# A change to a kernel

A Trainium2 kernel in raw Bass. Each change is traced through the code before it is run; then its result is given, and at the end why.

## The inputs

From the reference program:

~~~python
kernel_name = 'mk_adaln_attn_ffn_d1_seqx_r2_8c72aa'
~~~

The reference program's inputs, by name, type and shape:

~~~text
x: float32 [2, 2048, 512]
cond_1024: float32 [2, 512]
L0_cond_conv_b: float32 [512]
L0_cond_Wp: float32 [512, 128]
L0_cond_bp: float32 [128]
L0_cond_Ws: float32 [512, 64]
L0_cond_bs: float32 [64]
L0_cond_A_log: float32 [64]
L0_cond_dt_log: float32 [64]
L0_cond_Wo: float32 [64, 512]
L0_cond_bo: float32 [512]
L0_attn_ln_g: float32 [512]
L0_attn_ln_b: float32 [512]
L0_attn_W_in: float32 [512, 2048]
L0_attn_conv_w: float32 [1024, 1, 4]
L0_attn_conv_b: float32 [1024]
L0_attn_W_b: float32 [1024, 16]
L0_attn_W_c: float32 [1024, 16]
L0_attn_W_delta: float32 [1024, 1024]
L0_attn_b_delta: float32 [1024]
L0_attn_log_A: float32 [1024, 16]
L0_attn_Dp: float32 [1024]
L0_attn_W_out: float32 [1024, 512]
L0_cond2_base_layer: float32 [512, 512]
L0_cond2_w1: float32 [512, 512]
L0_cond2_b1: float32 [512]
L0_cond2_w2: float32 [512, 8192]
L0_cond2_b2: float32 [8192]
L0_cond2_ln_g: float32 [512]
L0_cond2_ln_b: float32 [512]
L0_ffn_w1: float32 [2048, 512]
L0_ffn_b1: float32 [2048]
L0_ffn_w2: float32 [512, 2048]
L0_ffn_b2: float32 [512]
~~~

## The kernel

This version passes the check below. Parts that the changes do not touch are left out, as marked.

~~~python
from contextlib import ExitStack
import concourse.bass as bass
from concourse import mybir
ALU = mybir.AluOpType
ACT = mybir.ActivationFunctionType
F32 = mybir.dt.float32
BF16 = mybir.dt.bfloat16
AX = mybir.AxisListType
P = 128
B, L, D = 2, 2048, 512
T = 256
NBLK = B * L // T
NT = T // P
KD = D // P
N0 = 64
DI = 1024
ND = DI // P
NS = 16
G = 4
NG = NS // G
NQ = ND * NG
RING = 4
# ... lines 23 to 28 stand in the diff
V_TAP, V_CONVB, V_BP, V_BS, V_ALOG, V_DTLOG = 0, 8, 12, 13, 14, 15
# ... lines 30 to 36 stand in the diff
TURN = ["GT0", "GT1", "GT2"]
def jobs_of(k, bank):
    return [j for j in BANK if BANK[j] == bank and (k >= 1 or j not in BACK) and (0 <= k < NBLK or j not in TURN)
            and (k < NBLK - 1 or j in BACK + TURN)]
def jobs_before(job, k):
    bank = BANK[job]
    if isinstance(k, int):
        return sum(len(jobs_of(i, bank)) for i in range(-1, k)) + jobs_of(k, bank).index(job)
    mine = jobs_of(1, bank)
    first = len(jobs_of(-1, bank)) + len(jobs_of(0, bank))
    return len(mine) * k + (first - len(mine) + mine.index(job))
def wait(eng, sem, value):
    if isinstance(value, int) and value <= 0:
        return
    eng.wait_ge(sem, value)
def scan_phase(nc, V, big, s_big, vec, xT_in, w_p, w_s, w_o, w_in, w_bc, w_delta, w_out, f_w1, f_w2, c2_w1, c2_w2,
               lr_dram, x2_dram):
    ctx = ExitStack()
    with ctx:
        def sb(name, shape, dt=F32):
            return ctx.enter_context(nc.sbuf_tensor(name, shape, dt))
        def pb(name, shape, dt=F32):
            return ctx.enter_context(nc.psum_tensor(name, shape, dt))
        def sem(name):
            return ctx.enter_context(nc.semaphore(name))
# ... lines 62 to 64 left out
        Wo = sb("Wo", [N0 + 1, D])
        Win = big[0][:, :].rearrange("p (k c) -> p k c", k=KD)
        Wbc = sb("Wbc", [P, ND, 2 * NS])
        Wd = big[1][:, :].rearrange("p (k c) -> p k c", k=ND)
        Wout = sb("Wout", [P, ND, D])
        nA = sb("nA", [P, ND, NS])
        ident = sb("ident", [P, P])
        half = sb("half", [P, NT + G])
        sc0 = sb("sc0", [P, 8])
        xT = sb("xT", [P, KD, T + 1])
# ... lines 75 to 94 stand in the diff
        Bbc = sb("Bbc", [P, NS, T])
        Cbc = sb("Cbc", [P, NS, T])
        ring = sb("ring", [P, RING, G, T])
        Wp = ring[:, 0, 0:2, :].rearrange("p a (b c) -> p (a b) c", c=2 * N0)
        carry = sb("carry", [P, 2, ND, NS])
        xdp = sb("xdp", [P, 2, T])
        gbuf = sb("gbuf", [P, 2, NT, P])
        x2row = sb("x2row", [P, D])
        chunk = [v.rearrange("p (k c) -> p k c", k=KD) for v in (
            delta[:, 0, :, :].rearrange("p a b -> p (a b)"), zs[:, 0, :, :].rearrange("p a b -> p (a b)"),
            xb[:, 0, :, :].rearrange("p a b -> p (a b)"))]
        wfree = Wtap[:, :, :, :].rearrange("p a b c -> p (a b c)")
        ct = wfree[:, 0:6 * KD].rearrange("p (i d b) -> p i d b", i=3, b=2)
# ... lines 108 to 119 stand in the diff
        s_w = [sem(f"s_w{i}") for i in range(8)]
        s_xload = sem("s_xload")
        s_ident = sem("s_ident")
        s_zero = sem("s_zero")
# ... lines 124 to 126 left out
        full = [sem(f"bank_full{i}") for i in range(2)]
        free = [sem(f"bank_free{i}") for i in range(2)]
        s_e0 = sem("s_e0")
        s_tanh = sem("s_tanh")
        s_l0 = sem("s_l0")
        s_c0 = sem("s_c0")
# ... lines 133 to 147 stand in the diff
        s_bl = [sem(f"s_bl{g}") for g in range(NG)]
        s_cl = [sem(f"s_cl{g}") for g in range(NG)]
        s_dexp = sem("s_dexp")
        s_dmin = sem("s_dmin")
        s_dln = sem("s_dln")
        s_delta = sem("s_delta")
# ... lines 154 to 183 left out
        def delta_ready(eng, k, dt):
            eng.wait_ge(s_delta, 4 * k + dt // 2 + 1)
        LATE = 2
        def row_slot(c):
            return 10 + c * 22 // (NCH - LATE)
        @block.sync
        def _(sp):
# ... lines 191 to 198 stand in the diff
            sp.dma_start(Wout[:, :, :], w_out).then_inc(s_w[6], 16)
# ... lines 200 to 205 stand in the diff
                    sp.wait_ge(s_gate, ND * k)
                    sp.dma_start(chunk[1], c2_w2[0]).then_inc(s_chunk[0], 16)
                    sp.wait_ge(full[BANK["DL3"]], jobs_before("DL3", k - 1) + 1)
                    for i, w in enumerate((f_w1, f_w2)):
                        sp.dma_start(big[i][:, :], w).then_inc(s_big[i], 16)
                if back:
                    for tt in range(NT):
                        sp.wait_ge(free[BANK[f"WOUT{tt}"]], jobs_before(f"WOUT{tt}", k) + 1)
                        sp.dma_start(x2_dram[bass.ds(k - 1, 1), tt].rearrange("a p d -> (a p) d"),
                                     x2row[:, :]).then_inc(s_st[tt], 16)
                if last:
                    def keep_row(c):
                        sp.wait_ge(s_rowcp, c + 1)
                        sp.dma_start(lr_dram[c], xw[:, c % 2, :]).then_inc(s_rowst[c % 2], 16)
                    for c in range(1, NCH):
                        if c == 1:
                            sp.wait_ge(full[BANK["WOUT1"]], jobs_before("WOUT1", k) + 1)
# ... lines 223 to 232 left out
                if front:
                    bpar = 1 - par
                    sp.wait_ge(free[BANK["BC"]], jobs_before("BC", k) + 1)
                    sp.dma_start(bc_dram[bpar], bcs[:, :]).then_inc(s_bcw, 16)
                    sp.wait_ge(s_bcw, 16 * n + 16)
                    def bload(g):
                        if scan:
                            sp.wait_ge(s_bx, NQ * n - NG + g + 1)
                        sp.dma_start(Bbc[:, G * g:G * g + G, :],
                                     bc_dram[bpar:bpar + 1, G * g:G * g + G, :].to_broadcast([P, G, T]))\
                            .then_inc(s_bl[g], 16)
                    def cload(g):
                        if scan:
                            sp.wait_ge(s_hc, NQ * n - NG + g + 1)
# ... lines 247 to 258 stand in the diff
                step(2 * i + 1, 1, True, True, True)
                step(2 * i + 2, 0, True, True, True)
            step(NBLK - 3, 1, True, True, True)
            step(NBLK - 2, 0, True, True, True)
            step(NBLK - 1, 1, False, True, True)
            step(NBLK, 0, False, True, False)
            sp.wait_ge(s_st[0], 16 * NBLK)
            sp.wait_ge(s_st[1], 16 * NBLK + 16)
        @block.gpsimd
        def _(pool):
            nc.gpsimd.memset(ident[:, :], 1.0).then_inc(s_zero, 1)
            nc.gpsimd.memset(half[:, 0:NT], -0.5).then_inc(s_zero, 1)
            nc.gpsimd.memset(half[:, NT:NT + G], 1.0).then_inc(s_zero, 1)
# ... lines 272 to 285 stand in the diff
                    dt, g = q // NG, q % NG
                    if front and q == 8:
                        rstd(k + 1)
                    if isinstance(k, int) and k == NBLK - 1:
                        if q == 0:
                            pool.wait_ge(full[BANK["PRJ"]], jobs_before("PRJ", k - 1) + 1)
# ... lines 292 to 316 left out
        def _(act):
# ... lines 318 to 323 left out
            def step(k, par, front, back, scan):
                n, fp = k + 1, 1 - par
                def take(job, step_of=k):
                    act.wait_ge(full[BANK[job]], jobs_before(job, step_of) + 1)
                    return work[BANK[job]]
                def prj():
# ... lines 330 to 332 left out
                    nc.scalar.activation(e0[:, :], ps[0:N0, 0:T], ACT.Exp, bias=sc0[0:N0, 4:5]).then_inc(s_e0, 1)
                    wait(act, s_c0, 6 * n)
                    nc.scalar.activation(c0[:, :], ps[N0:P, 0:T], ACT.Tanh, bias=sc0[N0:P, 4:5]).then_inc(s_tanh, 1)
                def prj_ln():
                    act.wait_ge(s_c0, 6 * n + 1)
                    nc.scalar.activation(e0[:, :], e0[:, :], ACT.Ln, bias=1.0).then_inc(s_l0, 1)
                def wout(tt):
                    job = f"WOUT{tt}"
                    ps = take(job)
                    if tt:
                        act.wait_ge(s_st[0], 16 * k)
# ... lines 344 to 367 stand in the diff
                        wait(act, s_gate, ND * k)
                    nc.scalar.activation(zs[:, fp, j // 2, 512 * (j % 2):512 * (j % 2) + 512], ps[:, :], ACT.Copy)\
# ... lines 370 to 387 stand in the diff
                def zsilu():
                    for j in range(NT * DI // 512):
                        act.wait_ge(free[BANK[f"Z{j}"]], jobs_before(f"Z{j}", k) + 1)
                    for tt in range(NT):
                        v = zs[:, fp, tt, :]
                        r = nc.scalar.activation(v, v, ACT.Silu)
                    r.then_inc(s_zs, 1)
                def bc():
                    ps = take("BC")
                    wait(act, s_bcw, 16 * n)
                    nc.scalar.activation(bcs[:, :], ps[0:2 * NS, 0:T], ACT.Copy).then_inc(free[BANK["BC"]], 1)
                def dexp(j, late):
# ... lines 400 to 403 left out
                    for m in range(2):
                        mt = 2 * j + m
                        bias = V[:, V_BD + mt:V_BD + mt + 1]
                        nc.scalar.activation(lnbuf[:, j % 2, T * m:T * m + T], ps[:, T * m:T * m + T], ACT.Exp,
                                             bias=bias).then_inc(s_dexp, 1)
# ... lines 409 to 414 left out
                def gT(pair, gp):
                    ps = take(f"GT{pair}")
                    nc.scalar.activation(xb[:, gp, 2 * pair:2 * pair + 2, :],
                                         ps[:, :].rearrange("p (m t) -> p m t", m=2), ACT.Copy)\
                        .then_inc(free[BANK[f"GT{pair}"]], 1)
                def gelu():
                    act.wait_ge(s_h, 1)
                    for m in range(KD):
                        r = nc.scalar.activation(hT[:, m, :], work[0][:, 8 + 2 * m:8 + 2 * m + 2], ACT.Gelu,
                                                 bias=V[:, V_C2B1 + m:V_C2B1 + m + 1])
                    r.then_inc(s_hT, 1)
                def rowcopy(c):
                    act.wait_ge(s_row, c + 1)
                    if c < 2:
                        act.wait_ge(s_delta, 4 * NBLK)
# ... lines 430 to 437 stand in the diff
                             27: [lambda: dexp(1, False)], 28: [lambda: dln(1, False), lambda: zcopy(3)],
# ... lines 439 to 447 stand in the diff
                        job()
                    for job in (next_plan.get(q, []) if front else []):
                        job()
                    if scan and q in turned:
                        gT(turned[q], par)
                    if isinstance(k, int) and k == NBLK - 1:
# ... lines 454 to 469 left out
                    for i in range(G):
                        s = G * g + i
                        r = nc.scalar.activation(a_ps[q % 2][:, i, :], delta[:, par, dt, :], ACT.Exp,
                                                 scale=nA[:, dt, s:s + 1])
# ... lines 474 to 476 left out
        def _(dve):
# ... lines 478 to 486 left out
            dve.tensor_scalar(sc0[0:N0, 3:4], sc0[0:N0, 2:3], 1.0, None, ALU.add).then_inc(s_setD, 1)
            dve.wait_ge(s_ident, 1)
            dve.tensor_scalar(nA[:, :, :], nA[:, :, :], -1.0, None, ALU.mult).then_inc(s_setD, 1)
            dve.wait_ge(s_w[0], 16)
            for tap in range(2):
                for d in range(KD):
# ... lines 493 to 498 stand in the diff
                n, fp = k + 1, 1 - par
                def gates0():
                    dve.wait_ge(s_e0, n + 1)
                    dve.tensor_scalar(e0[:, :], e0[:, :], CAP, None, ALU.min).then_inc(s_c0, 1)
                def scan0():
                    base = 6 * n
                    ps = work[BANK["PRJ"]]
                    dve.wait_ge(s_l0, n + 1)
                    dve.scalar_tensor_tensor(e0[:, :], ps[0:N0, 0:T], sc0[0:N0, 4:5], e0[:, :],
                                             ALU.add, ALU.max).then_inc(s_c0, 1)
                    dve.wait_ge(s_c0, base + 2)
                    dve.scalar_tensor_tensor(st0[:, :], ps[0:N0, T:2 * T], V[0:N0, V_BS:V_BS + 1], e0[:, :],
                                             ALU.add, ALU.mult).then_inc(free[BANK["PRJ"]], 1)
                    dve.wait_ge(free[BANK["PRJ"]], jobs_before("PRJ", k) + 1)
                    dve.tensor_tensor_scan(st0[:, :], sc0[0:N0, 3:4].to_broadcast([N0, T]), st0[:, :], carry0[:, fp:fp + 1],
                                           ALU.mult, ALU.add).then_inc(s_c0, 1)
                    dve.wait_ge(s_tanh, n + 1)
                    dve.wait_ge(s_c0, base + 3)
                    dve.tensor_copy(carry0[:, fp:fp + 1], st0[:, T - 1:T]).then_inc(s_c0, 1)
                    dve.scalar_tensor_tensor(y0[0:N0, :], st0[:, :], sc0[0:N0, 1:2], c0[:, :],
                                             ALU.mult, ALU.mult).then_inc(s_c0, 1)
                def keep_y0():
# ... lines 521 to 563 stand in the diff
                def dmax(j, late):
                    dve.wait_ge(free[BANK[f"DL{j}"]], jobs_before(f"DL{j}", k - 1 if late else k) + 1)
                    dve.wait_ge(s_dln, 4 * (k if late else n) + j + 1)
                    d = delta[:, par if late else fp, 2 * j:2 * j + 2, :].rearrange("p a b -> p (a b)")
                    dve.tensor_tensor(d, d, lnbuf[:, j % 2, :], ALU.max).then_inc(s_delta, 1)
                def gate(dt, kk, gp):
                    dve.wait_ge(s_tr, NQ * kk + NG * dt + NG)
                    dve.wait_ge(s_zs, kk + 1)
                    if dt % 2 == 0 and (dt > 0 or back):
                        last = f"GT{(dt // 2 - 1) % (ND // 2)}"
                        dve.wait_ge(full[BANK[last]], jobs_before(last, k) + 1)
                    dve.tensor_tensor(gbuf[:, dt % 2, :, :], yT_ps[:, :, :], zs[:, gp, :, P * dt:P * dt + P],
                                      ALU.mult).then_inc(s_gate, 1)
# ... lines 577 to 599 left out
                def bx(q):
# ... lines 601 to 610 left out
                    dve.tensor_tensor(ring[:, q % RING, :, :],
                                      u_ps.rearrange("p (a t) -> p a t", a=1).to_broadcast([P, G, T]),
                                      Bbc[:, G * g:G * g + G, :], ALU.mult).then_inc(s_bx, 1)
                def scans(q):
# ... lines 615 to 617 left out
                    for i in range(G):
                        s = G * g + i
                        r = dve.tensor_tensor_scan(ring[:, q % RING, i, :], a_ps[q % 2][:, i, :],
# ... lines 621 to 634 stand in the diff
                        job()
                    if isinstance(k, int) and k == NBLK - 1 and q in (3, 5, 7):
                        cond_norm((q - 3) // 2)
# ... lines 638 to 650 left out
        def _(pe):
            pe.wait_ge(s_w[0], 16)
            pe.wait_ge(s_vec, 16)
            for d in range(KD):
# ... lines 655 to 662 stand in the diff
                    if isinstance(k, int) and k == -1:
                        pe.wait_ge(s_w[i], 16)
                def give(job):
                    wait(pe, free[BANK[job]], jobs_before(job, k))
                    return work[BANK[job]]
                def prj(part):
# ... lines 669 to 671 left out
                    if part == 0:
                        give("PRJ")
                        pe.wait_ge(s_xload, 16 * n + 16)
# ... lines 675 to 679 left out
                    else:
                        for d in range(KD):
                            r = pe.matmul(ps[0:N0, T:2 * T], Ws[:, d, :], xT[:, d, 1:T + 1],
                                          start=(d == 0), stop=(d == KD - 1))
                        r.then_inc(full[BANK["PRJ"]], 1)
                def wo(tt):
# ... lines 686 to 723 stand in the diff
                    pe.wait_ge(s_xb, 2 * n + 2)
                    for d in range(ND):
                        r = pe.matmul(ps[0:2 * NS, 0:T], Wbc[:, d, :], xb[:, fp, d, :],
                                      start=(d == 0), stop=(d == ND - 1))
                    r.then_inc(full[BANK["BC"]], 1)
                def dl(j, part):
# ... lines 730 to 737 left out
                    if part == 3:
                        r.then_inc(full[BANK[f"DL{j}"]], 1)
                def wout(tt, part):
                    job = f"WOUT{tt}"
                    ps = work[BANK[job]]
                    if part == 0:
                        give(job)
                        pe.wait_ge(free[BANK["GT3"]], jobs_before("GT3", k) + 1)
                        pe.wait_ge(s_c0, 6 * k)
                        pe.matmul(ps[:, :], y0k[:, fp, P * tt:P * tt + P], Wo[:, :], start=True, stop=False)
                    for d in ((0, 1), (2, 3, 4), (5, 6, 7))[part]:
                        r = pe.matmul(ps[:, :], xb[:, fp, d, P * tt:P * tt + P], Wout[:, d, :],
                                      start=False, stop=(d == ND - 1))
                    if part == 2:
                        r.then_inc(full[BANK[job]], 1)
                def turn_states(q, kk):
                    dt, g = q // NG, q % NG
                    if g == 0:
                        wait(pe, s_gate, ND * kk + dt)
                        pe.wait_ge(s_xdp, ND * kk + dt + 1)
# ... lines 758 to 767 left out
                def turn_gated(pair, kk):
# ... lines 769 to 792 left out
                def factor_row(c):
# ... lines 794 to 798 left out
                    for d in range(KD):
                        r = pe.matmul(work[0][0:2, :], hT[:, d, :], chunk[(c + 1) % 3][:, d, :],
                                      start=(d == 0), stop=(d == KD - 1))
                    r.then_inc(s_row, 1)
# ... lines 803 to 817 stand in the diff
                if isinstance(k, int) and k == 0:
# ... lines 819 to 824 stand in the diff
                        turn_states(q - 1, k)
                    for of, job, *which in plan.get(q, []):
                        if wanted[of]:
                            job(*which)
                    if isinstance(k, int) and k == NBLK - 1:
# ... lines 830 to 841 left out
def ffn_phase(nc, V, big, s_big, x_in, x2_dram, lr_dram, c2_b2, base, b1, b2, out):
    ctx = ExitStack()
    with ctx:
        def sb(name, shape, dt=F32):
            return ctx.enter_context(nc.sbuf_tensor(name, shape, dt))
        def pb(name, shape, dt=F32):
            return ctx.enter_context(nc.psum_tensor(name, shape, dt))
        def sem(name):
            return ctx.enter_context(nc.semaphore(name))
# ... lines 851 to 855 left out
        ident = sb("fident", [P, P])
# ... lines 857 to 861 left out
        with setup:
            def tb(name, shape, dt=F32):
                return setup.enter_context(nc.sbuf_tensor(name, shape, dt))
# ... lines 865 to 885 left out
            def _(pool):
# ... lines 887 to 891 left out
                nc.gpsimd.affine_select(out=ident[:, :], in_=ident[:, :], compare_op=ALU.is_equal, fill=0.0,
                                        base=0, pattern=[[-1, P]], channel_multiplier=1).then_inc(z["sel"], 1)
# ... lines 894 to 1029 left out
        def _(pool):
            def add(j, p):
# ... lines 1032 to 1152 left out
        def _(dve):
# ... lines 1154 to 1156 left out
            def factors(m, smax, done, j, wi):
                base = 5 * j
# ... lines 1159 to 1211 left out
def build(nc, a):
    x2_dram = nc.dram_tensor("x2_rows", (NBLK, NT, P, D), F32, kind="Internal").ap()
    lr_dram = nc.dram_tensor("lr_rows", (2 * RANK, 2, D), F32, kind="Internal").ap()
    with ExitStack() as ctx:
        V = ctx.enter_context(nc.sbuf_tensor("V", [P, NV], F32))
        big = [ctx.enter_context(nc.sbuf_tensor(f"big{i}", [P, KD * F], F32)) for i in range(2)]
        s_big = [ctx.enter_context(nc.semaphore(f"s_big{i}")) for i in range(2)]
# ... lines 1219 to 1222 left out
def kernel(**inputs):
# ... lines 1224 to 1245 left out
    xT = np.stack([xp[n % 2, :, :, (n // 2) * T:(n // 2) * T + T + 1].transpose(1, 0, 2) for n in range(NBLK)])
# ... lines 1247 to 1257 left out
        "base": tiles(i["L0_cond2_base_layer"]),
        "f_w1": tiles(i["L0_ffn_w1"].T).reshape(P, KD * F), "f_w2": tiles(i["L0_ffn_w2"].T).reshape(P, KF * D),
# ... lines 1260 to 1270 left out
~~~

## The check

Each version is built for the chip and then run in the instruction-level simulator with its race detector on. The run must end, and the outputs must be finite and agree with the reference within bounds. A version can fail by a data race, a semaphore race, a deadlock, NaN or inf, wrong values, a read of memory that it has not written, or a refusal by the build. The simulator fills memory that was never written with NaN and refuses most reads of bytes that still belong to an earlier tile. The race detector takes semaphore waits and drains, with what follows from them, as order. Queue order serves between TensorE's matmuls and transposes, except in the row-tile case below; on another engine it does not order a compute instruction's write after an earlier compute instruction's read, whatever the distance. It also counts as data races, when nothing orders them, two engines on one PSUM bank and 32-partition quadrant, reads included; two matmuls from different row tiles of one tiling mode into one bank and quadrant; and two Pool instructions in which different Q7 cores both read or both write the same 16 partitions, the cores being counted from each operand's start partition. A wait on an engine's compute instruction covers its earlier compute instructions. Most reads of SBUF or PSUM bytes last written under another tensor's name are refused, padding included.

## Change 1, to the kernel above

~~~diff
--- before.py
+++ after.py
@@ -23,6 +23,7 @@
 F = 2048
 KF = F // P
 RANK = 8
+NY = N0 + 2
 EPS = 1e-5
 MAGIC = 12582912.0
 CAP = 2.0 ** 40
@@ -30,7 +31,7 @@
 V_LNG, V_LNB, V_CW, V_CB, V_BD, V_DP, V_LOGA = 16, 20, 24, 56, 64, 72, 80
 V_COND, V_L2G, V_L2B, V_C2B1 = 208, 216, 220, 224
 NV = 228
-BANK = {"PRJ": 0, "GT3": 1, "WOUT0": 1, "WO0": 0, "WO1": 0, "WOUT1": 1, "XNT0": 0, "XNT1": 1, "GT0": 1,
+BANK = {"PRJ": 0, "GT3": 1, "WOUT0": 1, "WO0": 0, "WO1": 0, "WOUT1": 1, "YT": 0, "YB": 1, "GT0": 1,
         "XB0": 0, "XB1": 1, "XB2": 0, "XB3": 1, "Z0": 0, "Z1": 1, "Z2": 0, "GT1": 1, "BC": 1, "DL0": 0, "DL1": 1,
         "Z3": 0, "GT2": 1, "DL2": 0, "DL3": 1}
 BACK = ["GT3", "WOUT0", "WOUT1"]
@@ -75,20 +76,20 @@
         e0 = sb("e0", [N0, T])
         c0 = sb("c0", [N0, T])
         st0 = sb("st0", [N0, T])
-        y0 = sb("y0", [N0 + 1, T])
-        y0k = sb("y0k", [N0 + 1, 2, T])
+        y0 = sb("y0", [NY, T])
         carry0 = sb("carry0", [N0, 2])
         stat = sb("stat", [P, NT, 6])
         mv = sb("mv", [P, NT, 2])
         mark = sb("mark", [P, 1])
-        nrm = sb("nrm", [P, 3, NT])
-        xnT = xT[:, :, 0:T]
+        nrm = sb("nrm", [P, 2, NT])
         zs = sb("zs", [P, 2, NT, DI])
-        xbr_buf = sb("xbr", [P, 4 * (T + 3)])
-        xbr = xbr_buf[:, :].rearrange("p (s m t) -> p s m t", s=2, m=2)
-        lnbuf = xbr_buf[:, 0:2 * 2 * T].rearrange("p (s t) -> p s t", s=2)
-        xn = xbr_buf[:, 0:NT * D].rearrange("p (a d) -> p a d", a=NT)
-        chist = sb("chist", [P, 2, ND, 3])
+        ln_full = sb("lnbuf", [P, 2 * 2 * T])
+        lnbuf = ln_full[:, :].rearrange("p (s t) -> p s t", s=2)
+        Mx = big[0][0:NY, 0:4 * DI].rearrange("p (k c) -> p k c", k=4)
+        Mz = big[0][0:NY, 4 * DI:5 * DI]
+        y0k = big[0][0:N0 + 1, 6 * DI:6 * DI + 2 * T].rearrange("p (b t) -> p b t", b=2)
+        y0r = sb("y0r", [P, NT, NY])
+        y0s = sb("y0s", [NY, 2, T + 3])
         xb = sb("xb", [P, 2, ND, T])
         delta = sb("delta", [P, 2, ND, T])
         bcs = st0[0:2 * NS, :]
@@ -108,12 +109,17 @@
         cs = wfree[:, 32:36].rearrange("p (i b) -> p i b", i=2)
         hT = wfree[:, 40:40 + 2 * KD].rearrange("p (d b) -> p d b", b=2)
         ones = wfree[:, 128:128 + P]
-        xw = xbr_buf[0:2, 0:2 * D].rearrange("p (s c) -> p s c", s=2)
+        xw = ln_full[0:2, 0:2 * D].rearrange("p (s c) -> p s c", s=2)
+        Woc = gbuf[0:N0 + 1, :, :, :].rearrange("p a b c -> p (a b c)")
+        WoTg = xdp[:, :, :].rearrange("p a b -> p (a b)")[:, 0:KD * NY].rearrange("p (d n) -> p d n", d=KD)
+        MTk = ring[:, 1:RING, :, :].rearrange("p a b c -> p (a b c)")[:, 0:ND * 4 * NY]\
+            .rearrange("p (m k n) -> p m k n", m=ND, k=4)
         cond = V[:, V_COND:V_COND + 2 * KD].rearrange("p (d b) -> p d b", b=2)
         NCH = 2 * RANK
         a_ps = [pb(f"a_ps{i}", [P, G, T]) for i in range(2)]
         work = [pb(f"work{i}", [P, 512]) for i in range(2)]
         yT_ps = pb("yT_ps", [P, NT, P])
+        abank = [a_ps[i // 2][:, 2 * (i % 2):2 * (i % 2) + 2, :].rearrange("p a b -> p (a b)") for i in range(4)]
         u_full = pb("u_ps", [P, 512])
         u_ps = u_full[:, 0:T]
         s_vec = sem("s_vec")
@@ -133,15 +139,16 @@
         s_y0k = sem("s_y0k")
         s_stat = sem("s_stat")
         s_rstd = sem("s_rstd")
-        s_nrm = sem("s_nrm")
-        s_xn = sem("s_xn")
-        s_xnT = sem("s_xnT")
-        s_zcp = sem("s_zcp")
-        s_hin = sem("s_hin")
-        s_xbr = sem("s_xbr")
-        s_tap = sem("s_tap")
-        s_hout = sem("s_hout")
-        s_conv = sem("s_conv")
+        s_yh = sem("s_yh")
+        s_woc = sem("s_woc")
+        s_wot = sem("s_wot")
+        s_wog = sem("s_wog")
+        s_mz = sem("s_mz")
+        s_mzc = sem("s_mzc")
+        s_mxt = sem("s_mxt")
+        s_mxs = sem("s_mxs")
+        s_mxp = sem("s_mxp")
+        s_mxc = sem("s_mxc")
         s_xb = sem("s_xb")
         s_zs = sem("s_zs")
         s_bcw = sem("s_bcw")
@@ -191,8 +198,8 @@
             sp.dma_start(V[:, :], vec).then_inc(s_vec, 16)
             sp.dma_start(Wp[:, :, :], w_p).then_inc(s_w[0], 16)
             sp.dma_start(xT[:, :, :], xT_in[0]).then_inc(s_xload, 16)
+            sp.dma_start(Wo[:, :], w_o).then_inc(s_w[2], 16)
             sp.dma_start(Ws[:, :, :], w_s).then_inc(s_w[1], 16)
-            sp.dma_start(Wo[:, :], w_o).then_inc(s_w[2], 16)
             sp.dma_start(big[0][:, :], w_in).then_inc(s_w[3], 16)
             sp.dma_start(Wbc[:, :, :], w_bc).then_inc(s_w[4], 16)
             sp.dma_start(big[1][:, :], w_delta).then_inc(s_w[5], 16)
@@ -200,6 +207,10 @@
             def step(k, par, front, back, scan):
                 n = k + 1
                 last = isinstance(k, int) and k == NBLK - 1
+                if front and not (isinstance(k, int) and k == NBLK - 2):
+                    sp.wait_ge(full[BANK["PRJ"]], jobs_before("PRJ", k) + 1)
+                    sp.dma_start(xT[:, :, :], xT_in[bass.ds(n + 1, 1)].rearrange("a p k t -> (a p) k t"))\
+                        .then_inc(s_xload, 16)
                 if last:
                     sp.wait_ge(s_scan, NQ * k)
                     sp.dma_start(chunk[0], c2_w1).then_inc(s_cw1, 16)
@@ -247,12 +258,7 @@
                         sp.dma_start(Cbc[:, G * g:G * g + G, :],
                                      bc_dram[bpar:bpar + 1, NS + G * g:NS + G * g + G, :].to_broadcast([P, G, T]))\
                             .then_inc(s_cl[g], 16)
-                    bload(0), bload(1)
-                    if not (isinstance(k, int) and k == NBLK - 2):
-                        sp.wait_ge(full[BANK["Z3"]], jobs_before("Z3", k) + 1)
-                        sp.dma_start(xT[:, :, :], xT_in[bass.ds(n + 1, 1)].rearrange("a p k t -> (a p) k t"))\
-                            .then_inc(s_xload, 16)
-                    cload(0), bload(2), cload(1), bload(3), cload(2), cload(3)
+                    bload(0), bload(1), cload(0), bload(2), cload(1), bload(3), cload(2), cload(3)
             step(-1, 1, True, False, False)
             step(0, 0, True, False, True)
             with sp.Fori(0, (NBLK - 4) // 2) as i:
@@ -272,14 +278,15 @@
             nc.gpsimd.memset(y0[:, :], 1.0).then_inc(s_zero, 1)
             nc.gpsimd.memset(carry0[:, :], 0.0).then_inc(s_zero, 1)
             nc.gpsimd.memset(carry[:, :, :, :], 0.0).then_inc(s_zero, 1)
-            nc.gpsimd.memset(chist[:, :, :, :], 0.0).then_inc(s_zero, 1)
+            nc.gpsimd.memset(y0s[:, :, :], 0.0).then_inc(s_zero, 1)
+            nc.gpsimd.memset(y0r[:, :, :], 1.0).then_inc(s_zero, 1)
             nc.gpsimd.memset(x2row[:, :], 0.0).then_inc(s_st[1], 16)
-            pool.wait_ge(s_zero, 7)
+            pool.wait_ge(s_zero, 8)
             nc.gpsimd.affine_select(out=ident[:, :], in_=ident[:, :], compare_op=ALU.is_equal, fill=0.0,
                                     base=0, pattern=[[-1, P]], channel_multiplier=1).then_inc(s_ident, 1)
             ident1 = half[:, NT:NT + G].rearrange("p (g o) -> p g o", o=1)
             def rstd(n):
-                pool.wait_ge(s_stat, 4 * n + 4)
+                pool.wait_ge(s_stat, 2 * n + 2)
                 nc.gpsimd.tensor_tensor(nrm[:, 1, :], nrm[:, 0, :], half[:, 0:NT], ALU.pow).then_inc(s_rstd, 1)
             def step(k, par, front, back, scan):
                 for q in range(NQ):
@@ -344,24 +351,29 @@
                     else:
                         act.wait_ge(s_st[1], 16 * k)
                     nc.scalar.activation(x2row[:, :], ps[:, :], ACT.Copy).then_inc(free[BANK[job]], 1)
-                def x1copy(tt):
-                    ps = take(f"WO{tt}")
-                    wait(act, s_delta, 4 * n)
-                    nc.scalar.activation(xn[:, tt, :], ps[:, :], ACT.Copy).then_inc(free[BANK[f"WO{tt}"]], 1)
-                def norm():
-                    act.wait_ge(s_nrm, 2 * n + 2)
+                def y0scale():
+                    ps = take("YT")
+                    act.wait_ge(s_rstd, n + 1)
                     for tt in range(NT):
-                        r = nc.scalar.activation(xn[:, tt, :], xn[:, tt, :], ACT.Identity, bias=nrm[:, 2, tt:tt + 1],
+                        r = nc.scalar.activation(y0r[:, tt, 0:N0 + 1], ps[:, NY * tt:NY * tt + N0 + 1], ACT.Copy,
                                                  scale=nrm[:, 1, tt:tt + 1])
-                    r.then_inc(s_xn, 1)
-                def turn(j):
-                    ps = take(f"XNT{j}")
-                    for i in range(2):
-                        d = 2 * j + i
-                        r = nc.scalar.activation(xnT[:, d, :], ps[:, T * i:T * i + T], ACT.Identity,
-                                                 bias=V[:, V_LNB + d:V_LNB + d + 1],
-                                                 scale=V[:, V_LNG + d:V_LNG + d + 1])
-                    r.then_inc(free[BANK[f"XNT{j}"]], 1)
+                    r.then_inc(free[BANK["YT"]], 1)
+                def y0back():
+                    ps = take("YB")
+                    nc.scalar.activation(y0s[:, fp, 0:3], y0s[:, fp, T:T + 3], ACT.Copy).then_inc(s_yh, 1)
+                    act.wait_ge(s_yh, n + 1)
+                    nc.scalar.activation(y0s[:, fp, 3:T + 3], ps[0:NY, 0:T], ACT.Copy).then_inc(free[BANK["YB"]], 1)
+                def mz_copy():
+                    act.wait_ge(s_mz, 2)
+                    for c in range(2):
+                        nc.scalar.activation(Mz[:, 512 * c:512 * c + 512], abank[2 + c][0:NY, :], ACT.Copy)\
+                            .then_inc(s_mzc, 1)
+                def mx_copy():
+                    for m in range(ND):
+                        act.wait_ge(s_mxp, m + 1)
+                        nc.scalar.activation(Mx[:, :, P * m:P * m + P],
+                                             abank[2 + m % 2][0:NY, :].rearrange("p (k c) -> p k c", k=4), ACT.Copy)\
+                            .then_inc(s_mxc, 1)
                 def zcopy(j):
                     ps = take(f"Z{j}")
                     if j == 0:
@@ -370,18 +382,14 @@
                         .then_inc(free[BANK[f"Z{j}"]], 1)
                 def xcopy(j):
                     ps = take(f"XB{j}")
-                    if j >= 2:
-                        act.wait_ge(s_conv, 24 * n + 6 * (j - 1))
-                    nc.scalar.activation(xbr[:, j % 2, :, 3:T + 3], ps[:, :].rearrange("p (m t) -> p m t", m=2),
-                                         ACT.Copy).then_inc(s_xbr, 1)
                     for m in range(2):
                         mt = 2 * j + m
                         r = nc.scalar.activation(xb[:, fp, mt, :], ps[:, T * m:T * m + T], ACT.Identity,
-                                                 bias=V[:, V_CB + mt:V_CB + mt + 1],
-                                                 scale=V[:, V_CW + 4 * mt + 3:V_CW + 4 * mt + 4])
+                                                 bias=V[:, V_CB + mt:V_CB + mt + 1])
                     r.then_inc(free[BANK[f"XB{j}"]], 1)
                 def silu():
-                    act.wait_ge(s_conv, 24 * n + 24)
+                    for j in (ND // 2 - 2, ND // 2 - 1):
+                        act.wait_ge(free[BANK[f"XB{j}"]], jobs_before(f"XB{j}", k) + 1)
                     for i in range(2):
                         v = xb[:, fp, 4 * i:4 * i + 4, :].rearrange("p a b -> p (a b)")
                         nc.scalar.activation(v, v, ACT.Silu).then_inc(s_xb, 1)
@@ -430,8 +438,7 @@
                     else:
                         act.wait_ge(s_rowst[c % 2], 16 * (c // 2))
                     nc.scalar.activation(xw[:, c % 2, :], work[0][0:2, :], ACT.Copy).then_inc(s_rowcp, 1)
-                next_plan = {5: [prj], 6: [prj_ln], 8: [lambda: x1copy(0)], 9: [lambda: x1copy(1)], 11: [norm],
-                             12: [lambda: turn(0), lambda: turn(1)], 14: [lambda: xcopy(0)],
+                next_plan = {5: [prj], 6: [prj_ln], 10: [y0scale], 11: [y0back], 14: [lambda: xcopy(0)],
                              15: [lambda: xcopy(1)], 16: [lambda: xcopy(2)], 17: [lambda: xcopy(3)],
                              18: [lambda: zcopy(0)], 19: [lambda: zcopy(1), silu], 21: [lambda: zcopy(2)],
                              22: [bc], 25: [lambda: dexp(0, False)], 26: [lambda: dln(0, False)],
@@ -439,9 +446,12 @@
                              30: [zsilu], 32: [lambda: dexp(2, False)]}
                 scan_plan = {2: [lambda: dln(2, True)], 3: [lambda: dexp(3, True)], 4: [lambda: dln(3, True)]}
                 turned = {13: 0, 20: 1, 28: 2}
-                back_plan = {6: [lambda: gT(ND // 2 - 1, fp)], 9: [lambda: wout(0)], 12: [lambda: wout(1)]}
+                back_plan = {6: [lambda: gT(ND // 2 - 1, fp)], 9: [lambda: wout(0)], 11: [lambda: wout(1)]}
                 for q in range(NQ + 1):
                     dt, g = q // NG, q % NG
+                    if isinstance(k, int) and k == -1 and q == 13:
+                        mz_copy()
+                        mx_copy()
                     for job in (scan_plan.get(q, []) if scan else []):
                         job()
                     for job in (back_plan.get(q, []) if back else []):
@@ -493,6 +503,18 @@
                     r = dve.tensor_scalar(Wtap[:, tap, d, :], Wp[:, d, :],
                                           V[:, V_TAP + 4 * tap + d:V_TAP + 4 * tap + d + 1], None, ALU.mult)
                 r.then_inc(s_setD, 1)
+            dve.wait_ge(s_w[2], 16)
+            dve.tensor_reduce(mark[0:N0 + 1, :], Wo[:, :], AX.X, ALU.add).then_inc(s_woc, 1)
+            dve.wait_ge(s_woc, 1)
+            dve.tensor_scalar(sc0[0:N0 + 1, 5:6], mark[0:N0 + 1, :], 1.0 / D, None, ALU.mult).then_inc(s_woc, 1)
+            dve.wait_ge(s_woc, 2)
+            dve.tensor_scalar(Woc, Wo[:, :], sc0[0:N0 + 1, 5:6], None, ALU.subtract).then_inc(s_woc, 1)
+            dve.tensor_copy(WoTg[:, :, N0 + 1], V[:, V_LNB:V_LNB + KD]).then_inc(s_wog, 1)
+            dve.wait_ge(s_wot, 1)
+            for d in range(KD):
+                r = dve.tensor_scalar(WoTg[:, d, 0:N0 + 1], abank[0][:, P * d:P * d + N0 + 1],
+                                      V[:, V_LNG + d:V_LNG + d + 1], None, ALU.mult)
+            r.then_inc(s_wog, 1)
             dve.wait_ge(s_biasmm, 1)
             dve.tensor_tensor(sc0[:, 4:5], work[0][:, 0:1], V[:, V_BP:V_BP + 1], ALU.add).then_inc(s_setD, 1)
             def step(k, par, front, back, scan):
@@ -521,43 +543,28 @@
                     if back:
                         dve.wait_ge(full[BANK["WOUT1"]], jobs_before("WOUT1", k) + 1)
                     dve.wait_ge(s_c0, 6 * n + 5)
-                    dve.tensor_copy(y0k[:, fp, :], y0[:, :]).then_inc(s_c0, 1)
+                    dve.tensor_copy(y0k[:, fp, :], y0[0:N0 + 1, :]).then_inc(s_c0, 1)
                 def stats():
                     for tt in range(NT):
-                        dve.wait_ge(free[BANK[f"WO{tt}"]], jobs_before(f"WO{tt}", k) + 1)
-                        dve.bn_stats(stat[:, tt, :], xn[:, tt, :]).then_inc(s_stat, 1)
-                    dve.wait_ge(s_stat, 4 * n + 2)
+                        job = f"WO{tt}"
+                        dve.wait_ge(full[BANK[job]], jobs_before(job, k) + 1)
+                        dve.bn_stats(stat[:, tt, :], work[BANK[job]][:, :]).then_inc(free[BANK[job]], 1)
+                    dve.wait_ge(free[BANK["WO1"]], jobs_before("WO1", k) + 1)
                     dve.memset(mark[:, :], 0.0)
                     for tt in range(NT):
                         r = dve.bn_aggr(mv[:, tt, :], stat[:, tt, :])
                     r.then_inc(s_stat, 1)
-                    dve.wait_ge(s_stat, 4 * n + 3)
+                    dve.wait_ge(s_stat, 2 * n + 1)
                     dve.tensor_scalar(nrm[:, 0, :], mv[:, :, 1], EPS, None, ALU.add).then_inc(s_stat, 1)
-                def stats2():
-                    dve.wait_ge(s_rstd, n + 1)
-                    dve.scalar_tensor_tensor(nrm[:, 2, :], mv[:, :, 0], -1.0, nrm[:, 1, :], ALU.mult, ALU.mult)\
-                        .then_inc(s_nrm, 2)
-                def hist(j):
-                    if j >= 2:
-                        dve.wait_ge(s_conv, 24 * n + 6 * (j - 1))
-                    else:
-                        dve.wait_ge(full[BANK["XNT1"]], jobs_before("XNT1", k) + 1)
-                        dve.wait_ge(full[BANK["XNT0"]], jobs_before("XNT0", k) + 1)
-                    dve.tensor_copy(xbr[:, j % 2, :, 0:3], chist[:, fp, 2 * j:2 * j + 2, :]).then_inc(s_hin, 1)
-                def conv(j):
-                    sl = j % 2
-                    dve.wait_ge(free[BANK[f"XB{j}"]], jobs_before(f"XB{j}", k) + 1)
-                    dve.wait_ge(s_hin, 4 * n + j + 1)
-                    dve.tensor_copy(chist[:, fp, 2 * j:2 * j + 2, :], xbr[:, sl, :, T:T + 3]).then_inc(s_hout, 1)
-                    base = 24 * n + 6 * j
-                    for c, tap in enumerate((2, 1, 0)):
-                        for m in range(2):
-                            mt = 2 * j + m
-                            if c:
-                                dve.wait_ge(s_conv, base + 2 * (c - 1) + m + 1)
-                            dve.scalar_tensor_tensor(xb[:, fp, mt, :], xbr[:, sl, m, tap:tap + T],
-                                                     V[:, V_CW + 4 * mt + tap:V_CW + 4 * mt + tap + 1],
-                                                     xb[:, fp, mt, :], ALU.mult, ALU.add).then_inc(s_conv, 1)
+                def mx_scale():
+                    for m in range(ND):
+                        if m % 4 == 0:
+                            dve.wait_ge(s_mxt, m // 4 + 1)
+                        ps = abank[m // 4][:, NY * (m % 4):NY * (m % 4) + NY]
+                        for tap in range(4):
+                            r = dve.tensor_scalar(MTk[:, m, tap, :], ps, V[:, V_CW + 4 * m + tap:V_CW + 4 * m + tap + 1],
+                                                  None, ALU.mult)
+                        r.then_inc(s_mxs, 1)
                 def dmin(j, late):
                     dve.wait_ge(s_dexp, 8 * (k if late else n) + 2 * j + 2)
                     dve.tensor_scalar(lnbuf[:, j % 2, :], lnbuf[:, j % 2, :], CAP, None, ALU.min).then_inc(s_dmin, 1)
@@ -621,14 +628,14 @@
                                                    ring[:, q % RING, i, :], carry[:, par, dt, s:s + 1],
                                                    ALU.mult, ALU.add)
                     r.then_inc(s_scan, 1)
-                next_plan = {4: [gates0], 5: [scan0], 8: [stats], 9: [stats2], 11: [keep_y0],
-                             12: [lambda: hist(0), lambda: hist(1)], 14: [lambda: conv(0), lambda: hist(2)],
-                             15: [lambda: conv(1), lambda: hist(3)], 16: [lambda: conv(2)], 17: [lambda: conv(3)],
+                next_plan = {4: [gates0], 5: [scan0], 8: [stats], 13: [keep_y0],
                              24: [lambda: dmin(0, False)], 25: [lambda: dmax(0, False)],
                              26: [lambda: dmin(1, False)], 27: [lambda: dmax(1, False)]}
                 scan_plan = {0: [lambda: dmin(2, True)], 2: [lambda: dmax(2, True), lambda: dmin(3, True)],
                              4: [lambda: dmax(3, True)]}
                 for q in range(NQ):
+                    if isinstance(k, int) and k == -1 and q == 12:
+                        mx_scale()
                     for job in (scan_plan.get(q, []) if scan else []):
                         job()
                     for job in (next_plan.get(q, []) if front else []):
@@ -655,8 +662,12 @@
                 r = pe.matmul(work[0][:, 0:1], Wp[:, d, :], V[:, V_CONVB + d:V_CONVB + d + 1],
                               start=(d == 0), stop=(d == KD - 1))
             r.then_inc(s_biasmm, 1)
+            pe.wait_ge(s_ident, 1)
+            pe.wait_ge(s_woc, 3)
+            for d in range(KD):
+                r = pe.transpose(abank[0][:, P * d:P * d + N0 + 1], Woc[:, P * d:P * d + P], ident[0:N0 + 1, 0:N0 + 1])
+            r.then_inc(s_wot, 1)
             pe.wait_ge(s_setD, 8)
-            pe.wait_ge(s_ident, 1)
             def step(k, par, front, back, scan):
                 n, fp = k + 1, 1 - par
                 def weights(i):
@@ -686,38 +697,61 @@
                     ps = give(f"WO{tt}")
                     weights(2)
                     pe.wait_ge(s_c0, 6 * n + 5)
-                    pe.matmul(ps[:, :], y0[:, P * tt:P * tt + P], Wo[:, :], start=True, stop=True)\
+                    pe.matmul(ps[:, :], y0[0:N0 + 1, P * tt:P * tt + P], Wo[:, :], start=True, stop=True)\
                         .then_inc(full[BANK[f"WO{tt}"]], 1)
-                def turn():
-                    pe.wait_ge(s_xn, n + 1)
-                    for j in range(2):
-                        ps = give(f"XNT{j}")
-                        for i in range(2):
-                            for tt in range(NT):
-                                d = 2 * j + i
-                                r = pe.transpose(ps[:, T * i + P * tt:T * i + P * tt + P],
-                                                 xn[:, tt, P * d:P * d + P], ident[:, :])
-                        r.then_inc(full[BANK[f"XNT{j}"]], 1)
+                def turn_y0():
+                    ps = give("YT")
+                    for tt in range(NT):
+                        r = pe.transpose(ps[:, NY * tt:NY * tt + NY], y0[:, P * tt:P * tt + P], ident[0:NY, 0:NY])
+                    r.then_inc(full[BANK["YT"]], 1)
+                def turn_back():
+                    ps = give("YB")
+                    pe.wait_ge(free[BANK["YT"]], jobs_before("YT", k) + 1)
+                    for tt in range(NT):
+                        r = pe.transpose(ps[0:NY, P * tt:P * tt + P], y0r[:, tt, :], ident[:, :])
+                    r.then_inc(full[BANK["YB"]], 1)
+                def make_m():
+                    weights(3)
+                    pe.wait_ge(s_wog, 2)
+                    for half in range(2):
+                        for m in range(4 * half, 4 * half + 4):
+                            for d in range(KD):
+                                r = pe.matmul(abank[half][:, NY * (m % 4):NY * (m % 4) + NY], Win[:, d, P * m:P * m + P],
+                                              WoTg[:, d, :], start=(d == 0), stop=(d == KD - 1))
+                        r.then_inc(s_mxt, 1)
+                    for c in range(2):
+                        for d in range(KD):
+                            r = pe.matmul(abank[2 + c][0:NY, :], WoTg[:, d, :],
+                                          Win[:, d, DI + 512 * c:DI + 512 * c + 512],
+                                          start=(d == 0), stop=(d == KD - 1))
+                        r.then_inc(s_mz, 1)
+                def turn_m():
+                    for m in range(ND):
+                        pe.wait_ge(s_mxs, m + 1)
+                        if m < 2:
+                            pe.wait_ge(s_mzc, m + 1)
+                        else:
+                            pe.wait_ge(s_mxc, m - 1)
+                        for tap in range(4):
+                            r = pe.transpose(abank[2 + m % 2][0:NY, P * tap:P * tap + P], MTk[:, m, tap, :], ident[:, :])
+                        r.then_inc(s_mxp, 1)
                 def x(j, m):
                     if j == 0 and m == 0:
-                        weights(3)
-                        for t in range(2):
-                            pe.wait_ge(free[BANK[f"XNT{t}"]], jobs_before(f"XNT{t}", k) + 1)
+                        pe.wait_ge(free[BANK["YB"]], jobs_before("YB", k) + 1)
+                        if isinstance(k, int) and k == -1:
+                            pe.wait_ge(s_mxc, ND)
                     ps = work[BANK[f"XB{j}"]] if m else give(f"XB{j}")
                     c = P * (2 * j + m)
-                    for d in range(KD):
-                        r = pe.matmul(ps[:, T * m:T * m + T], Win[:, d, c:c + P], xnT[:, d, :],
-                                      start=(d == 0), stop=(d == KD - 1))
+                    for tap in range(4):
+                        r = pe.matmul(ps[:, T * m:T * m + T], Mx[:, tap, c:c + P], y0s[:, fp, tap:tap + T],
+                                      start=(tap == 0), stop=(tap == 3))
                     if m:
                         r.then_inc(full[BANK[f"XB{j}"]], 1)
-                def z(j, part):
-                    ps = work[BANK[f"Z{j}"]] if part else give(f"Z{j}")
-                    tt, c = j // 2, DI + 512 * (j % 2)
-                    for d in (2 * part, 2 * part + 1):
-                        r = pe.matmul(ps[:, :], xnT[:, d, P * tt:P * tt + P], Win[:, d, c:c + 512],
-                                      start=(d == 0), stop=(d == KD - 1))
-                    if part:
-                        r.then_inc(full[BANK[f"Z{j}"]], 1)
+                def z(j):
+                    ps = give(f"Z{j}")
+                    tt, c = j // 2, 512 * (j % 2)
+                    pe.matmul(ps[:, :], y0s[:, fp, 3 + P * tt:3 + P * tt + P], Mz[:, c:c + 512],
+                              start=True, stop=True).then_inc(full[BANK[f"Z{j}"]], 1)
                 def bc():
                     ps = give("BC")
                     weights(4)
@@ -803,15 +837,15 @@
                 plan = {0: [("n", prj, 0), ("n", prj, 1)], 1: [("n", prj, 2)],
                         3: [("b", turn_gated, ND // 2 - 1, k - 1)], 4: [("b", wout, 0, 0)],
                         5: [("n", wo, 0), ("b", wout, 0, 1)], 6: [("b", wout, 0, 2), ("n", wo, 1)],
-                        7: [("b", wout, 1, 0)], 8: [("b", wout, 1, 1)], 9: [("b", wout, 1, 2)], 10: [("n", turn)],
+                        7: [("b", wout, 1, 0)], 8: [("b", wout, 1, 1)], 9: [("b", wout, 1, 2), ("n", turn_y0)],
+                        10: [("n", turn_back)],
                         11: [("s", turn_gated, 0, k), ("n", x, 0, 0), ("n", x, 0, 1)],
                         12: [("n", x, 1, 0), ("n", x, 1, 1)], 13: [("n", x, 2, 0), ("n", x, 2, 1)],
-                        14: [("n", x, 3, 0), ("n", x, 3, 1)], 15: [("n", z, 0, 0), ("n", z, 0, 1)],
-                        16: [("n", z, 1, 0), ("n", z, 1, 1)], 17: [("n", z, 2, 0)],
-                        18: [("n", z, 2, 1), ("s", turn_gated, 1, k)], 19: [("n", bc)],
+                        14: [("n", x, 3, 0), ("n", x, 3, 1)], 15: [("n", z, 0)], 16: [("n", z, 1)],
+                        18: [("n", z, 2), ("s", turn_gated, 1, k)], 19: [("n", bc)],
                         20: [("n", dl, 0, 0), ("n", dl, 0, 1)], 21: [("n", dl, 0, 2)],
                         22: [("n", dl, 0, 3), ("n", dl, 1, 0)], 23: [("n", dl, 1, 1), ("n", dl, 1, 2)],
-                        24: [("n", dl, 1, 3), ("n", z, 3, 0)], 25: [("n", z, 3, 1)],
+                        24: [("n", dl, 1, 3), ("n", z, 3)],
                         26: [("s", turn_gated, 2, k), ("n", dl, 2, 0)], 27: [("n", dl, 2, 1)],
                         28: [("n", dl, 2, 2), ("n", dl, 2, 3)], 29: [("n", dl, 3, 0)],
                         30: [("n", dl, 3, 1), ("n", dl, 3, 2)], 31: [("n", dl, 3, 3)]}
@@ -819,6 +853,10 @@
                     pe.wait_ge(s_w[6], 16)
                 wanted = {"b": back, "s": scan, "n": front}
                 for q in range(NQ):
+                    if isinstance(k, int) and k == -1 and q == 7:
+                        make_m()
+                    if isinstance(k, int) and k == -1 and q == 11:
+                        turn_m()
                     if back and q == 0:
                         turn_states(NQ - 1, k - 1)
                     if scan and q >= 1 and q % NG == 0:
~~~

### Trace

1. Inventory of the diff, in order.
- Constants: `NY = 66` is new. BANK swaps XNT0/XNT1 for YT (bank 0) and YB (bank 1).
- Buffers: `y0` grows to 66 rows. `xbr` and `chist` go, and `ln_full`, `y0r` and `y0s` come. `Mx`, `Mz` and `y0k` become views of `big[0]`.
- Setup views: `Woc` on gbuf, `WoTg` on xdp, `MTk` on ring slots 1..3, `abank` on a_ps. `xw` moves to `ln_full`.
- Semaphores: nine go, ten come.
- SP: `Wo` loads earlier, and the xT load moves to the start of the step.
- Pool: 8 memsets; `rstd` waits 2n+2.
- ACT: y0scale, y0back, mz_copy and mx_copy; xcopy is plain; wout(1) is at q=11.
- DVE: centring of Wo, WoTg, stats straight from PSUM, mx_scale; keep_y0 moves to q=13.
- PE: turn_y0, turn_back, make_m, turn_m, new x and z, new plan.

2. Shapes. MTk needs 8*4*66 = 2112 columns of 3*4*256 = 3072. WoTg needs 4*66 = 264 of 512. Woc needs 512 of 2*2*128 = 512. `big[0]` has KD*F = 8192 columns: Mx takes 0..4095, Mz 4096..5119, y0k 6144..6655. The views fit and are disjoint. The YT output is 2*66 columns. Each abank view is 512 fp32, one bank. SBUF: xbr 1036 floats becomes 1024, y0k (512) and chist go, y0r adds 132 and y0s 518; growth is small.

3. Setup order. Pool increments s_zero for ident, half twice, y0, carry0, carry, y0s and y0r: 8, which matches `wait_ge(s_zero, 8)`. s_woc goes 1, 2, 3, and PE waits 3 and s_ident before it transposes Woc into abank[0]. DVE waits s_wot 1 and writes WoTg. s_wog reaches 2 (the LNB copy and the last scaling), and make_m waits 2. Row 65 of y0 and column 65 of y0r are 1.0, so they carry the LNB term. y0s starts at zero, which gives zero padding for the conv in all rows.

4. Does overwriting Win in place race with make_m? Mz and Mx are written by ACT after `act.wait_ge(s_mz, 2)`, which is PE's last make_m increment and covers its earlier matmuls. y0k overlies Win[:, 3, 0:512], which the half-0 matmuls read. DVE's mx_scale at q=12 waits s_mxt 1 and 2 before keep_y0 at q=13. The later mz matmuls read Win[:, 3, 1024:2048], columns 7168 up, outside y0k. The w_in load precedes through `weights(3)`. Ordered at this end of the kernel.

5. turn_m. m=0 waits s_mxs 1 and s_mzc 1; m=1 waits s_mzc 2; m=2 waits s_mxc 1; m=7 waits s_mxc 6. ACT copies m after s_mxp m+1. DVE reads abank[0] and abank[1] while PE writes abank[2] and abank[3], so banks do not meet. ACT's q=13 copies come after y0scale (10) and y0back (11), whose PE parts (q 9, 10) precede turn_m (q 11). No cycle, and x waits s_mxc 8.

6. Bank order. PE issues on bank 0 PRJ, WO0, WO1, YT, XB0, XB2, Z0, Z2, DL0, Z3, DL2. On bank 1 it issues GT3, WOUT0, WOUT1, YB, GT0, XB1, XB3, Z1, GT1, BC, DL1, GT2, DL3. Both match the dict order. WO0 and WO1 are freed by bn_stats, one increment each. PE at q=6 needs WO0's release by DVE at q=8; the u_ps write of DVE is left out, but stats runs ahead of DVE's q=8 work. Nothing printed closes a cycle.

7. Steady state. s_stat gains 2 per step (aggr, add); waits 2n+1 and 2n+2 agree. s_c0 still gains 6. y0scale waits rstd n+1. y0back copies the 3 old columns, waits s_yh n+1, then overwrites 3..258. Readers of y0s two blocks back are PE matmuls before the YB increment, so `take("YB")` covers them. The next write of y0 by scan0 follows s_l0, behind ACT, behind PRJ, behind turn_y0. The xT load waits PRJ full; x and z no longer read xT. Those hold.

8. y0k has a longer life than Win had. Who else writes `big[0]`? In SP's `if last:`, k = NBLK-1 = 15: `sp.wait_ge(s_gate, ND * k)` = 120, then `sp.wait_ge(full[BANK["DL3"]], jobs_before("DL3", k - 1) + 1)`, then `sp.dma_start(big[i][:, :], w)` with f_w1 reshaped to (P, KD*F). That writes all 8192 columns, y0k's 6144..6655 included. Before the change y0k was its own tensor, and the last reader of `big[0]` was Win through x and z of step 14, ahead of DL3 of step 14.

9. Who reads y0k after that? wout has `pe.matmul(ps[:, :], y0k[:, fp, P * tt:P * tt + P], Wo[:, :], start=True, stop=False)`. Step 15 has back=True, par=1, fp=0, and reads block 14's y0k in q 4 and q 7. Step 16 is `step(NBLK, 0, False, True, False)`, fp=1, and reads block 15's y0k. keep_y0 runs only with front and is absent from both steps, so nothing rewrites y0k.

10. Does a wait order them? SP waits s_scan 480, s_gate 120 and DL3 of step 14. All are satisfiable before wout of step 15: wout itself waits GT3 of step 15, which follows gate 120. SP's WOUT waits (`free[BANK[f"WOUT{tt}"]]`) stand after the f_w1 issue. On PE's side, wout waits its bank, GT3 and s_c0 6k; none is s_big. So the DMA write and the matmul read have no order in either direction. Step 16's read is behind no s_big wait in the printed lines either, and it comes a full step after the DMA's issue, so it would take f_w1's values as y0.

11. Ranking. The races looked for at setup and in the steady state close. The end-of-kernel overlap is met at step 15: the f_w1 DMA into `big[0]` against PE's reads of y0k, certain on every schedule because no wait joins them. Wrong values for the last block would follow, but the unordered access comes first. The forecast is a data race.

Verdict before the run: it fails with a data race (chance of passing: 4 in 100).

### Result

The version failed with a data race.

~~~text
RaceCondition: Single-core race (core 0)
READ(big0) without proper synchronization with prior op WRITE(big0) that updates s_big0 to 16, but this READ only waited on s_big0 >= 0. The prior op is SDMA packets on HWDGE queue of SP (qSPDynamicHW) engines 0,1,2,3,4,5,6,7,8,9,10,11,12,13,14,15 (#198 on engine 0).
Prior Instruction I-287 :  SP DMACopy wait:S[bank_full1]>=199 out=[dt.float32@big0_set:[[8192, 128], [1, 8192]]] in=[dt.float32@in_f_w1_set:[[8192, 128], [1, 8192]]] queue=qSPDynamicHW mode=Copy oob_is_err=True cce_op=AluOpType.bypass single_packet=False ant_dge_precooked=True  update:S[s_big0]+=16
Current Instruction I-6658 :  PE Matmult wait:S[s_c0]>=90 out=[dt.float32@work1_set:[[512, 128], [1, 512]]] in=[dt.float32@Wo_set:[[512, 65], [1, 512]], dt.float32@big0_set+6144:[[8192, 65], [1, 128]]] start_tensor_calc=True stop_tensor_calc=False tile_size=(128, 128) tile_position=(0, 0) 
~~~

## Trying a fix

Steps 8 to 10 found it: SP's `f_w1` load (I-287, `bank_full1` >= 199, DL3 of step 14) is unordered with PE's `y0k` read (I-6658, `s_c0` >= 90, step 15, column 6144). The load must follow step 16's `wout`; `big[1]` holds no `y0k`.

~~~diff
--- before.py
+++ after.py
@@ -218,6 +218,5 @@
                     sp.dma_start(chunk[1], c2_w2[0]).then_inc(s_chunk[0], 16)
                     sp.wait_ge(full[BANK["DL3"]], jobs_before("DL3", k - 1) + 1)
-                    for i, w in enumerate((f_w1, f_w2)):
-                        sp.dma_start(big[i][:, :], w).then_inc(s_big[i], 16)
+                    sp.dma_start(big[1][:, :], f_w2).then_inc(s_big[1], 16)
                 if back:
                     for tt in range(NT):
@@ -269,4 +268,5 @@
             step(NBLK - 1, 1, False, True, True)
             step(NBLK, 0, False, True, False)
+            sp.dma_start(big[0][:, :], f_w1).then_inc(s_big[0], 16)
             sp.wait_ge(s_st[0], 16 * NBLK)
             sp.wait_ge(s_st[1], 16 * NBLK + 16)
~~~

In step 16 SP already waits for ACT's release of WOUT1, which follows PE's last `y0k` read, so the moved load is ordered after every use. `s_big[0]` still gains 16 once, and no SBUF is added. The risks are a left-out wait on `s_big[0]` inside the scan phase, which would deadlock, and a later fault that this race hid. Both look unlikely; a pass is expected. Chance of passing: 86 in 100.

The patched version passed the check.

The run confirms that ordering the `f_w1` load behind WOUT1 of step 16 removes the race, and that no left-out wait on `s_big[0]` blocks the scan phase; the patched version was not run on a chip. The patch cures the fault. It gives up the load's overlap with steps 15 and 16 for all of `big[0]`, though only columns 6144 to 6655 hold `y0k`; `Mx` and `Mz` in the other columns are last read by `x` and `z` of step 14, ahead of DL3. "must follow step 16's `wout`" holds only while that step reads `y0k`: `y0` still holds block 15, so its read could move there.

## Why change 1 failed

Before the change `y0k` was its own tensor. The last readers of `big[0]` were `x` and `z` of step 14, ahead of DL3, so that wait protected the load.

The deciding rule is in the message and in the Trainium skill's architecture overview: engines are independent and ordered only by semaphores. A chip has the same missing order: step 16's read comes a full step after the load's issue and would likely take weights for activations (not run).

The trace in hindsight. The forecast was right. Steps 8 to 10 decided it, and they hold. The message names the step 15, q 4 read that step 9 lists. The recounts hold: 120 = 8*15, 480 = 32*15, slot 0 for block 14. Step 3 is wrong in a detail that did not matter: `y0scale` copies only columns 0 to 64 of each YT block, so column 65 of `y0r` alone carries the LNB term, and row 65 of `y0` is transposed but not read further. Step 1's 8 memsets are those that `s_zero` counts; Pool's memset of `x2row` is a ninth. Step 6 leaned on left-out `u_ps` lines for the absence of a cycle. The patched version keeps those plans, which settles that doubt and the setup order of steps 3 to 5 for the simulator. That step 16 would read f_w1's values was not run.

To carry over. When a tensor becomes a view of a larger buffer that is reloaded later, list every read of the view up to the last step, and check that the reload of its bytes is ordered after the last of them, as well as after the last reader of the buffer's other contents.
